# A change to a kernel

A Trainium2 kernel in Tile for eight cores. Each change is traced through the code before it is run; then its result is given, and at the end why.

## The inputs

From the reference program:

~~~python
kernel_name = 'mk_conv_preact_d4_conv_nhwc32_b369cd'
~~~

The reference program's inputs, by name, type and shape, before any split over the cores:

~~~text
x: bfloat16 [16, 224, 224, 32]
L0_conv_gamma: bfloat16 [32]
L0_conv_beta: bfloat16 [32]
L0_conv_moving_mean: bfloat16 [32]
L0_conv_moving_var: bfloat16 [32]
L1_conv_R_real: bfloat16 [32, 32, 32, 32]
L1_conv_R_imag: bfloat16 [32, 32, 32, 32]
L1_conv_W: bfloat16 [32, 32]
L1_conv_b: bfloat16 [32]
L2_conv_W: bfloat16 [7, 7, 1, 32]
L2_conv_b: bfloat16 [32]
L3_conv_R_real: bfloat16 [32, 32, 64, 64]
L3_conv_R_imag: bfloat16 [32, 32, 64, 64]
~~~

## The kernel

This version passes the check below.

~~~python
import math
import ml_dtypes
import numpy as np
import concourse.bass as bass
from concourse import mybir
from concourse.libnrt import (
    PhysicalAddress,
    get_dma_mask_from_physical,
    logical_to_physical_core_id,
)
from concourse.kernels.custom_comms.mesh import tile_mesh_alltoall_device
BF = mybir.dt.bfloat16
F32 = mybir.dt.float32
I32 = mybir.dt.int32
AL = mybir.AluOpType
AF = mybir.ActivationFunctionType
AX = mybir.AxisListType
GROUPS = [list(range(8))]
N = 224
J = 112
SCALES = (2, 4, 8, 16)
def input_shard_spec():
    ax = ("core_a", "core_b", "hbm")
    return {
        "x": (ax, None, None, None),
        "L1_conv_R_real": (None, None, ax, None),
        "L1_conv_R_imag": (None, None, ax, None),
        "L3_conv_R_real": (None, None, ax, None),
        "L3_conv_R_imag": (None, None, ax, None),
    }
def _row(t, r):
    if r < 56:
        h = 56 * t + r
    elif r < 59:
        h = 56 * t + r
    elif r < 62:
        h = 56 * t - 3 + (r - 59)
    else:
        return None
    return h if 0 <= h < N else None
def _in_row(u, p):
    if u == 0:
        return p if p < 123 else None
    if p < 112:
        return 112 + p
    return 101 + (p - 112) if p < 123 else None
def _zero_sum(m):
    b = m.astype(ml_dtypes.bfloat16).astype(np.float64)
    ulp = 2.0 ** (np.floor(np.log2(np.maximum(np.abs(b), 1e-30))) - 7)
    for k in range(1, m.shape[1]):
        used = set()
        for _ in range(40):
            e = b[:, k].sum()
            ok = [i for i in range(len(b)) if i not in used and ulp[i, k] <= abs(e) * 1.5 and b[i, k] != 0]
            if not ok or abs(e) < 1e-6:
                break
            i = min(ok, key=lambda i: abs(abs(e) - ulp[i, k]) + abs(b[i, k] - np.sign(e) * ulp[i, k] - m[i, k]) * 0.3)
            v = b[i, k] - np.sign(e) * ulp[i, k]
            if abs(e - np.sign(e) * ulp[i, k]) >= abs(e):
                break
            b[i, k] = float(np.float32(v).astype(ml_dtypes.bfloat16))
            used.add(i)
    return b
ALPHA2 = N / 256.0
def _consts():
    c = {}
    h = np.arange(N)
    s = 1.0 / 16.0
    for name, K in (("1", 32), ("3", 64)):
        a = np.arange(K)
        ang = 2 * np.pi * ((np.outer(h, a)) % N) / N
        Fm = np.stack([np.cos(ang) * s, -np.sin(ang) * s], -1).reshape(N, 2 * K)
        Fm = _zero_sum(Fm)
        Ft = np.zeros((128, 4, 2 * K))
        for q in range(2):
            for t in range(4):
                Ft[64 * q:64 * q + 56, t] = Fm[56 * t:56 * t + 56]
        c["F" + name] = Ft.reshape(128, -1)
        k = np.arange(K)[:, None]
        D = np.cos(np.pi * (h[None] + 0.5) * k / N) * np.where(k == 0, 1.0, math.sqrt(2.0)) / 16.0
        D = _zero_sum(D.T).T
        Dj = np.zeros((128, 2, K))
        for q in range(2):
            Dj[:J, q] = D[:, q::2].T
        c["D" + name] = Dj.reshape(128, -1)
        Dm = np.zeros((128, 2, J))
        for q in range(2):
            Dm[:K, q] = D[:, q::2]
        c["M" + name] = Dm.reshape(128, -1)
        w = np.where(a == 0, 1.0, 2.0)
        Gm = np.stack([np.cos(ang) * w * s, -np.sin(ang) * w * s], -1).reshape(N, 2 * K)
        if name == "1":
            G = np.zeros((128, 4, 64))
            for t in range(4):
                for r in range(64):
                    hh = _row(t, r)
                    if hh is not None:
                        G[:2 * K, t, r] = Gm[hh]
        else:
            G = np.zeros((128, 2, 128))
            for u in range(2):
                for t2 in range(2):
                    G[:, u, 64 * t2:64 * t2 + 56] = Gm[112 * u + 56 * t2:112 * u + 56 * t2 + 56].T
        c["G" + name] = G.reshape(128, -1)
    B = np.zeros((128, 4, 4, 64))
    sel = np.zeros((128, 4, 64))
    for t in range(4):
        for p in range(128):
            hi = _in_row(t // 2, p)
            if hi is None:
                continue
            for r in range(64):
                ho = _row(t, r)
                if ho is None:
                    continue
                sel[p, t, r] = hi == ho
                for k, sc in enumerate(SCALES):
                    lo = (sc - 1) // 2
                    B[p, t, k, r] = -lo <= hi - ho <= sc - 1 - lo
    c["B"] = B.reshape(128, -1)
    c["S"] = sel.reshape(128, -1)
    IK = np.zeros((128, 2, 64))
    for k, d in enumerate((-1.5, -0.5, 0.5, 1.5)):
        IK[64 * (k % 2):64 * (k % 2) + 64, k // 2] = np.eye(64) * d / (5 * math.log(2.0))
    c["IK"] = IK.reshape(128, -1)
    c["I"] = np.eye(128)
    S3 = np.zeros((128, 2, 64))
    S3[:64, 0] = np.eye(64)
    S3[64:, 1] = np.eye(64)
    c["S3"] = S3.reshape(128, -1)
    own = np.zeros((128, 1))
    own[0:56] = 1
    own[64:120] = 1
    c["own"] = own
    A = np.zeros((128, 56, 128))
    for ho in range(56):
        for par in range(2):
            for r in range(62):
                hi = r if r < 59 else r - 62
                dh = hi - ho + 3
                if 0 <= dh < 7:
                    A[par * 7 + dh, ho, par * 64 + r] = 1
    bf = np.concatenate([c[k] for k in ("F1", "F3", "D1", "D3", "M1", "M3", "G1", "G3", "B", "S", "IK", "I", "S3", "own")], 1)
    offs, o = {}, 0
    for k in ("F1", "F3", "D1", "D3", "M1", "M3", "G1", "G3", "B", "S", "IK", "I", "S3", "own"):
        offs[k] = (o, c[k].shape[1])
        o += c[k].shape[1]
    f = {}
    p = np.arange(128)
    f["I"] = np.eye(128)
    f["one"] = np.ones((128, 128))
    ch = np.arange(32)
    f["M32"] = ((p[:, None] % 32) // 2 == ch[None] // 2) / (2.0 * N * N)
    f["M16"] = ((p[:, None] % 32) // 2 == np.arange(16)[None]) * 1.0
    f["M16c"] = (p[:, None] // 8 == np.arange(16)[None]) * 1.0
    f["m4"] = (p[:, None] % 4 == np.arange(4)[None]) * 1.0
    f["sgn"] = np.where((p // 32) % 2 == 0, 1.0, -1.0)[:, None]
    mk = np.ones((128, 2))
    for q in range(2):
        mk[64 * q + 59:64 * q + 62, 0] = 0
        mk[64 * q + 56:64 * q + 59, 1] = 0
    f["edge"] = mk
    f["own"] = own
    f["eps"] = np.full((128, 1), 1e-7)
    ff = np.concatenate([f[k] for k in f], 1).astype(np.float32)
    foffs, o = {}, 0
    for k in f:
        foffs[k] = (o, f[k].shape[1])
        o += f[k].shape[1]
    return bf.astype(ml_dtypes.bfloat16), offs, ff, foffs, A[:14].reshape(14, -1).astype(ml_dtypes.bfloat16)
def kernel(tc, ins, outs):
    nc = tc.nc
    PS = bass.MemoryType.PSUM
    out = outs[0]
    pid = nc.sync.partition_id()
    pida = nc.scalar.partition_id()
    bfc, bo, f32c, fo, a_np = _consts()
    cb_d = nc.inline_tensor(bfc, name="cbf")
    cf_d = nc.inline_tensor(f32c, name="cf32")
    a_d = nc.inline_tensor(a_np, name="cband")
    V, S, T, P = nc.vector, nc.scalar, nc.tensor, nc.gpsimd
    ENG = [0]
    def mm(o, l, r, start=True, stop=True, pos=None):
        kw = {} if pos is None else {"tile_position": pos}
        T.matmul(o, l, r, start=start, stop=stop, **kw)
    def evac(o, i, eng=None):
        ENG[0] += 1
        if eng == "v" or (eng is None and ENG[0] % 2):
            V.tensor_copy(o, i)
        else:
            S.copy(o, i)
    with tc.tile_pool(name="const", bufs=1) as cp, tc.tile_pool(name="big", bufs=4, space=PS) as pb, tc.tile_pool(name="stat", bufs=2) as st, tc.tile_pool(name="dram", bufs=1, space=bass.MemoryType.DRAM) as dp:
        cb = cp.tile([128, bfc.shape[1]], BF, name="cb")
        cf = cp.tile([128, f32c.shape[1]], F32, name="cf")
        nc.scalar.dma_start(cb[:], cb_d[:])
        nc.scalar.dma_start(cf[:], cf_d[:])
        def cbv(k):
            o, n = bo[k]
            return cb[:, o:o + n]
        def cfv(k):
            o, n = fo[k]
            return cf[:, o:o + n]
        Ib = cbv("I")
        If = cfv("I")
        one = cfv("one")
        Bm = cbv("B").rearrange("p (t k r) -> p t k r", t=4, k=4)
        Sm = cbv("S").rearrange("p (t r) -> p t r", t=4)
        eps = cfv("eps")
        def rsqrt(dst, v, n, name):
            t_ = st.tile([128, n], F32, name="rs" + name)
            yi = dst[:].bitcast(I32)
            V.tensor_scalar(yi, v[:].bitcast(I32), 1, None, AL.logical_shift_right)
            V.tensor_scalar(yi, yi, -1, 0x5F375A00, AL.mult, AL.add)
            for _ in range(3):
                V.tensor_tensor(t_[:], dst[:], dst[:], AL.mult)
                V.tensor_tensor(t_[:], t_[:], v[:], AL.mult)
                V.tensor_scalar(t_[:], t_[:], -0.5, 1.5, AL.mult, AL.add)
                V.tensor_tensor(dst[:], dst[:], t_[:], AL.mult)
        X = [None, None]
        Xv = [None, None]
        XL = 32 * 4 * J
        def alloc_X(s, pool, **kw):
            X[s] = pool.tile([128, XL + 16], BF, name=f"X{s}", **kw)
            Xv[s] = X[s][:, :XL].rearrange("p (c t j) -> p c t j", c=32, t=4)
            V.memset(X[s][:, XL:], 0.0)
        alloc_X(0, cp)
        par = cp.tile([128, 4, 32], BF, name="par")
        for i, k in enumerate(("gamma", "beta", "moving_mean", "moving_var")):
            nc.gpsimd.dma_start(par[:, i, :], ins["L0_conv_" + k][:].unsqueeze(0).broadcast_to([128, 32]))
        Gc = cp.tile([128, 32], F32, name="Gc")
        Bc = cp.tile([128, 32], F32, name="Bc")
        gv = cp.tile([128, 32], F32, name="gv")
        V.tensor_scalar(gv[:], par[:, 3, :], 1e-3, None, AL.add)
        rsqrt(Gc, gv, 32, "G")
        V.tensor_tensor(Gc[:], Gc[:], par[:, 0, :], AL.mult)
        V.tensor_tensor(Bc[:], Gc[:], par[:, 2, :], AL.mult)
        V.tensor_tensor(Bc[:], par[:, 1, :], Bc[:], AL.subtract)
        bL1 = cp.tile([32, 1], BF, name="bL1")
        nc.gpsimd.dma_start(bL1[:], ins["L1_conv_b"][:].unsqueeze(1))
        b2 = cp.tile([128, 32], BF, name="b2")
        nc.gpsimd.dma_start(b2[:], ins["L2_conv_b"][:].unsqueeze(0).broadcast_to([128, 32]))
        b2s = cp.tile([128, 32], F32, name="b2s")
        V.tensor_scalar(b2s[:], b2[:], 2.25, None, AL.mult)
        wb = cp.tile([128, 128], BF, name="wb")
        w4 = cp.tile([128, 32], BF, name="w4")
        nc.gpsimd.dma_start(w4[:], ins["L1_conv_W"][:, :].unsqueeze(1).broadcast_to([32, 4, 32]))
        V.tensor_tensor(
            wb[:].rearrange("p (c t) -> p c t", t=4),
            w4[:].unsqueeze(2).broadcast_to([128, 32, 4]),
            cfv("m4").unsqueeze(1).broadcast_to([128, 32, 4]),
            AL.mult,
        )
        w1 = cp.tile([32, 32], BF, name="w1")
        nc.gpsimd.dma_start(w1[:], ins["L1_conv_W"][:, :])
        WT = cp.tile([32, 32], BF, name="WT")
        pw1 = pb.tile([32, 32], BF, name="pw1", tag="big")
        T.transpose(pw1[:], w1[:], Ib[0:32, 0:32])
        V.tensor_copy(WT[:], pw1[:])
        BD = cp.tile([128, 128], BF, name="BD")
        pw = pb.tile([128, 128], BF, name="pw", tag="big")
        T.transpose(pw[:], wb[:], Ib)
        V.tensor_copy(BD[:], pw[:])
        def rstd(mean, ex2, n, name):
            var = st.tile([128, n], F32, name="var" + name)
            V.tensor_tensor(var[:], mean, mean, AL.mult)
            V.tensor_tensor(var[:], ex2, var[:], AL.subtract)
            V.tensor_scalar(var[:], var[:], 0.0, 1e-5, AL.max, AL.add)
            r = st.tile([128, n], F32, name="r" + name)
            rsqrt(r, var, n, name)
            return var, r
        def L0_load(s, tag, eng):
            xin = mp.tile([128, 2, N, 32], BF, name=f"xin{s}", tag=tag)
            for u in range(2):
                for qt in range(4):
                    wsl = slice(56 * qt, 56 * qt + 56)
                    eng.dma_start(xin[0:112, u, wsl, :], ins["x"][s, 112 * u:112 * u + 112, wsl, :])
                lo = (112, 101)[u]
                eng.dma_start(xin[112:123, u], ins["x"][s, lo:lo + 11])
            return xin
        def L0_stats(s, xin, pool):
            gs = pb.tile([128, 2, 512], F32, name="gp", tag="big")
            gp, sp = gs[:, 0, 0:128], gs[:, 1, 0:1]
            n = 0
            for u in range(2):
                for b in range(56):
                    blk = xin[0:112, u, 4 * b:4 * b + 4, :].rearrange("p w c -> p (w c)")
                    mm(gp, blk, blk, start=n == 0, stop=n == 111)
                    mm(sp, blk, cbv("own")[0:1, :].broadcast_to([112, 1]) if False else onesb[0:112, :], start=n == 0, stop=n == 111)
                    n += 1
            s2 = pool.tile([128, 2], F32, name="s2")
            junk = pool.tile([128, 128], F32, name="junk")
            V.scalar_tensor_tensor(junk[:], gp, 1.0, If, AL.mult, AL.mult, accum_out=s2[:, 1:2])
            V.tensor_copy(s2[:, 0:1], sp)
            tmp = pool.tile([128, 64], F32, name="tmps")
            for k in range(2):
                V.tensor_scalar(tmp[:, 32 * k:32 * k + 32], cfv("M32"), s2[:, k:k + 1], None, AL.mult)
            tot = pb.tile([128, 64], F32, name="tot", tag="big")
            mm(tot[:], one, tmp[:])
            tots = pool.tile([128, 64], F32, name="tots")
            V.tensor_copy(tots[:], tot[:])
            mean = tots[:, 0:32]
            var, r = rstd(mean, tots[:, 32:64], 32, "0")
            ext = pool.tile([128, 64], F32, name="ext")
            V.memset(ext[:], 0.0)
            xq = xin[0:112].rearrange("p u (q w) c -> p (u q) (w c)", q=4)
            tr = [pool.tile([128, 1792], BF, name="tr%d" % k) for k in range(2)]
            OPS = (AL.max, AL.min)
            for i in range(1, 8):
                for k, op in enumerate(OPS):
                    V.tensor_tensor(tr[k][0:112], xq[:, 0] if i == 1 else tr[k][0:112], xq[:, i], op)
            w = 28
            while w >= 7:
                for k, op in enumerate(OPS):
                    a = tr[k]
                    V.tensor_tensor(a[0:112, 0:32 * w], a[0:112, 0:32 * w], a[0:112, 32 * w:64 * w], op)
                w //= 2
            for k, op in enumerate(OPS):
                V.tensor_reduce(
                    ext[0:112, 32 * k:32 * k + 32], tr[k][0:112, 0:224].rearrange("p (w c) -> p c w", c=32), AX.X, op
                )
            et = pb.tile([64, 128], F32, name="et", tag="big")
            T.transpose(et[:, 0:112], ext[0:112, :], If[0:112, 0:112])
            ev = pool.tile([64, 1], F32, name="ev")
            V.tensor_reduce(ev[0:32], et[0:32, 0:112], AX.X, AL.max)
            V.tensor_reduce(ev[32:64], et[32:64, 0:112], AX.X, AL.min)
            dg = pool.tile([64, 64], F32, name="dg")
            V.tensor_scalar(dg[:], If[0:64, 0:64], ev[:], None, AL.mult)
            eb = pb.tile([128, 64], F32, name="eb", tag="big")
            mm(eb[:], one[0:64, :], dg[:])
            nx = pool.tile([128, 64], F32, name="nx")
            for k in range(2):
                V.tensor_tensor(nx[:, 32 * k:32 * k + 32], eb[:, 32 * k:32 * k + 32], mean, AL.subtract)
                V.tensor_tensor(nx[:, 32 * k:32 * k + 32], nx[:, 32 * k:32 * k + 32], r[:], AL.mult)
            mx = pool.tile([128, 1], F32, name="mx")
            mn = pool.tile([128, 1], F32, name="mn")
            V.tensor_reduce(mx[:], nx[:, 0:32], AX.X, AL.max)
            V.tensor_reduce(mn[:], nx[:, 32:64], AX.X, AL.min)
            di = pool.tile([128, 1], F32, name="di")
            V.tensor_tensor(di[:], mx[:], mn[:], AL.subtract)
            V.tensor_scalar(di[:], di[:], 1e-7, None, AL.add)
            V.reciprocal(di[:], di[:])
            mn2 = pool.tile([128, 1], F32, name="mn2")
            V.tensor_scalar(mn2[:], mn[:], 1.0 + 2e-6, None, AL.mult)
            Ac = pool.tile([128, 32], F32, name="Ac")
            V.tensor_scalar(Ac[:], r[:], di[:], None, AL.mult)
            tau = pool.tile([128, 32], F32, name="tau")
            V.reciprocal(tau[:], r[:])
            V.tensor_scalar(tau[:], tau[:], mn2[:], None, AL.mult)
            V.tensor_tensor(tau[:], tau[:], mean, AL.add)
            return tau, Ac
        def L0_main(s, xin, tau, Ac, pool, cgs):
            for cg in cgs:
                for ci in range(4):
                    c = 4 * cg + ci
                    V.tensor_scalar(
                        zr[0:123, ci, :, 8:232], xin[0:123, :, :, c], tau[0:123, c:c + 1], Ac[0:123, c:c + 1], AL.subtract, AL.mult
                    )
                z = zr[0:123].rearrange("p c u w -> p (c u) w")
                ss = [pool.tile([128, 8, 240], BF, name="s%dt" % k, bufs=2) for k in (2, 4, 8)]
                s2, s4, s8 = [x[0:123] for x in ss]
                V.tensor_tensor(s2[:, :, 0:239], z[:, :, 0:239], z[:, :, 1:240], AL.add)
                V.tensor_tensor(s4[:, :, 1:238], s2[:, :, 0:237], s2[:, :, 2:239], AL.add)
                s16 = pool.tile([128, 8, 240], BF, name="s16t", bufs=1)[0:123]
                P.tensor_tensor(s8[:, :, 3:236], s4[:, :, 1:234], s4[:, :, 5:238], AL.add)
                P.tensor_tensor(s16[:, :, 7:232], s8[:, :, 3:228], s8[:, :, 11:236], AL.add)
                sv = [x.rearrange("p (c u) w -> p c u w", u=2) for x in (s2, s4, s8, s16)]
                Ls = []
                for kp in range(2):
                    L = pool.tile([128, 2, 4, 4, J], BF, name="L", bufs=3)
                    for q in range(2):
                        for u in range(2):
                            m = pb.tile([128, 2, 512], F32, name="m", tag="big")
                            for t2 in range(2):
                                for k2 in range(2):
                                    k = 2 * kp + k2
                                    o = 8 + q
                                    mm(
                                        m[64 * k2:64 * k2 + 64, t2, 0:448],
                                        Bm[0:123, 2 * u + t2, k, :],
                                        sv[k][:, :, u, o:o + 223:2],
                                        pos=(0, 64 * k2),
                                    )
                            S.activation(
                                L[:, q, :, 2 * u:2 * u + 2, :].rearrange("p c t j -> p t c j"),
                                m[:, :, 0:448].rearrange("p t (c j) -> p t c j", c=4),
                                AF.Ln,
                                bias=eps[:, 0:1],
                            )
                    Ls.append(L)
                for ch in range(2):
                    nm = pb.tile([128, 2, 512], F32, name="nm", tag="big")
                    for b in range(2):
                        ci = 2 * ch + b
                        c = 4 * cg + ci
                        for kp in range(2):
                            for q in range(2):
                                mm(
                                    nm[64 * q:64 * q + 64, b, 0:448],
                                    DG[:, c, kp, :],
                                    Ls[kp][:, q, ci].rearrange("p t j -> p (t j)"),
                                    start=kp == 0,
                                    stop=False,
                                    pos=(0, 64 * q),
                                )
                        for t in range(4):
                            for q in range(2):
                                mm(
                                    nm[64 * q:64 * q + 64, b, t * J:(t + 1) * J],
                                    Sm[0:123, t, :],
                                    xin[0:123, t // 2, q:q + 223:2, c],
                                    start=False,
                                    stop=t == 3,
                                    pos=(0, 64 * q),
                                )
                        dst = X[s][:, 448 * c:448 * c + 448]
                        if b == 0:
                            V.tensor_scalar(dst, nm[:, b, 0:448], Bc[:, c:c + 1], None, AL.add)
                        else:
                            S.activation(dst, nm[:, b, 0:448], AF.Identity, bias=Bc[:, c:c + 1])
        onesb = cp.tile([128, 1], BF, name="onesb")
        V.memset(onesb[:], 1.0)
        with tc.tile_pool(name="main", bufs=1, reuse_waits="tile") as mp:
            W = [None]
            def sumsq(s, name):
                acc = st.tile([128, 16], F32, name="acc")
                for g in range(16):
                    xs_ = X[s][:, 896 * g:896 * g + 896]
                    if g % 2 == 0:
                        sq = mp.tile([128, 896], BF, name="sqA", tag="sqA")
                        S.activation(sq[:], xs_, AF.Square, accum_out=acc[:, g:g + 1])
                    else:
                        sq = mp.tile([128, 896], BF, name="sqV", tag="sqV")
                        V.scalar_tensor_tensor(sq[:], xs_, 1.0, xs_, AL.mult, AL.mult, accum_out=acc[:, g:g + 1])
                accm = st.tile([128, 16], F32, name="accm")
                V.tensor_scalar(accm[:], acc[:], cfv("own"), 1.0 / (2.0 * N * N), AL.mult, AL.mult)
                return accm
            def finish(accm, lhs, sums, name):
                tot = pb.tile([128, 32], F32, name="gtot", tag="big")
                mm(tot[:, 0:16], lhs, sums)
                mm(tot[:, 16:32], one, accm[:])
                tots = st.tile([128, 32], F32, name="gtots")
                V.tensor_copy(tots[:], tot[:])
                _, r = rstd(tots[:, 0:16], tots[:, 16:32], 16, "g" + name)
                return tots[:, 0:16], r
            def gstats(s, name):
                accm = sumsq(s, name)
                ps = pb.tile([128, 32], F32, name="gst", tag="big")
                own = cbv("own")
                for g in range(16):
                    for b in range(7):
                        mm(ps[:, g:g + 1], X[s][:, 896 * g + 128 * b:896 * g + 128 * b + 128], own, start=b == 0, stop=b == 6)
                sv = st.tile([128, 16], F32, name="sv")
                V.tensor_scalar(sv[:], ps[:, 0:16], 1.0 / (2.0 * N * N), None, AL.mult)
                return finish(accm, one, sv[:], name)
            def perpart(v, name, mk="M16"):
                j = st.tile([128, 16], F32, name="pj")
                o = st.tile([128, 1], F32, name=name)
                V.scalar_tensor_tensor(j[:], v, 1.0, cfv(mk), AL.mult, AL.mult, accum_out=o[:])
                return o
            def fwd(s, L, K, gl):
                accm = sumsq(s, L)
                Fm = cbv("F" + L).rearrange("p (t a) -> p t a", t=4)
                Dv = cbv("D" + L).rearrange("p (q k) -> p q k", q=2)
                Tt = mp.tile([128, 2, 2 * K, 32], BF, name="Tt", tag="T")
                nch = 512 // (2 * K)
                for cc in range(32 // nch):
                    tp = pb.tile([128, 2, 512], F32, name="tp", tag="big")
                    for ci in range(nch):
                        c = cc * nch + ci
                        for t in range(4):
                            for q in range(2):
                                base = (c * 4 + t) * J
                                mm(
                                    tp[:, q, ci * 2 * K:(ci + 1) * 2 * K],
                                    X[s][64 * q:64 * q + 56, base:base + 128],
                                    Fm[64 * q:64 * q + 56, t, :],
                                    start=t == 0,
                                    stop=t == 3,
                                    pos=(64 * q, 0),
                                )
                    for q in range(2):
                        evac(
                            Tt[0:J, q, :, cc * nch:(cc + 1) * nch].rearrange("p a c -> p c a"),
                            tp[0:J, q, :].rearrange("p (c a) -> p c a", c=nch),
                        )
                Vs = (mp if L == "1" else W[0]).tile([128, 8, gl * K], BF, name="Vs" + L, tag="Vs" + L, bufs=2)
                Vf = Vs[:].rearrange("p d f -> p (d f)")
                G = K // 2
                gpt = min(G, 1024 // K)
                for gg in range(G // gpt):
                    vp = pb.tile([128, 2, 512], F32, name="vp", tag="big")
                    vf = vp[:].rearrange("p b f -> p (b f)")
                    for gi in range(gpt):
                        g = gg * gpt + gi
                        for q in range(2):
                            mm(
                                vf[:, gi * K:gi * K + K],
                                Tt[0:J, q, 4 * g:4 * g + 4, :].rearrange("p a c -> p (a c)"),
                                Dv[0:J, q, :],
                                start=q == 0,
                                stop=q == 1,
                            )
                    if gg == 0:
                        dc = st.tile([32, 1], F32, name="dc")
                        V.tensor_copy(dc[:], vf[0:32, 0:1])
                        sums = st.tile([32, 16], F32, name="sums")
                        V.tensor_scalar(sums[:], cfv("M16")[0:32], dc[:], 128.0 / (N * N), AL.mult, AL.mult)
                        mean, r = finish(accm, one[0:32], sums[:], L)
                        rp = perpart(r[:], "rp" + L)
                        rpc = perpart(r[:], "rpc" + L, "M16c")
                        mpp = perpart(mean, "mp" + L)
                        rm = st.tile([128, 1], F32, name="rm" + L)
                        V.tensor_tensor(rm[:], rp[:], mpp[:], AL.mult)
                        V.tensor_scalar(rp[:], rp[:], ALPHA2 ** -2, None, AL.mult)
                    V.tensor_scalar(Vf[:, gg * gpt * K:(gg + 1) * gpt * K], vf[:, 0:gpt * K], rp[:], None, AL.mult)
                    if gg == 0:
                        rms = st.tile([128, 1], F32, name="rms" + L)
                        V.tensor_scalar(rms[:], rm[:], N / ALPHA2, None, AL.mult)
                        V.tensor_scalar(Vf[0:32, 0:1], vf[0:32, 0:1], rp[0:32], rms[0:32], AL.mult, AL.subtract)
                Vr = (mp if L == "1" else W[0]).tile([128, 8, gl * K], BF, name="Vr" + L, tag="Vr" + L, bufs=2)
                tile_mesh_alltoall_device(tc, Vr[:], Vs[:], replica_groups=GROUPS)
                return rpc, rm, Vr
            def mix(s, L, K, gl, Rq, Vr):
                npair = gl * K
                Yr = (mp if L == "1" else W[0]).tile([128, 8, npair], BF, name="Yr" + L, tag="Vs" + L, bufs=2)
                ppt = min(npair, 128)
                for h in range(npair // ppt):
                    yp = pb.tile([128, 2, 512], F32, name="yp", tag="big")
                    yf = yp[:].rearrange("p b f -> p (b f)")
                    for pi in range(ppt):
                        pr = h * ppt + pi
                        for k2 in range(2):
                            sl = slice(64 * k2, 64 * k2 + 64)
                            mm(yf[sl, 8 * pi:8 * pi + 8], Rq[sl, pr, :], Vr[sl, :, pr], pos=(64 * k2, 64 * k2))
                    evac(
                        Yr[:, :, h * ppt:(h + 1) * ppt],
                        yf[:, 0:8 * ppt].rearrange("p (r i) -> p i r", i=8),
                    )
                Y = (mp if L == "1" else W[0]).tile([128, 8, npair], BF, name="Y" + L, tag="Vr" + L, bufs=2)
                tile_mesh_alltoall_device(tc, Y[:], Yr[:], replica_groups=GROUPS)
                return Y
            def inv_u(s, L, K, Y):
                G = K // 2
                Yg = Y[:].rearrange("p d (g k) -> p (d g) k", k=K)
                Yt = mp.tile([128, 32, 2 * K], BF, name="Yt", tag="R1")
                gpt = 8
                for gg in range(G // gpt):
                    yp = pb.tile([128, 8, 128], BF, name="ytp", tag="big")
                    for gi in range(gpt):
                        T.transpose(yp[0:K, gi, :], Yg[:, gg * gpt + gi, :], Ib)
                    evac(
                        Yt[0:K, :, gg * gpt * 4:(gg + 1) * gpt * 4].rearrange("p i a -> p a i"),
                        yp[0:K].rearrange("p g (a i) -> p (g a) i", i=32),
                    )
                U = mp.tile([128, 32, 224], BF, name="U", tag="T")
                Mv = cbv("M" + L)
                for i4 in range(8):
                    up = pb.tile([128, 2, 512], F32, name="up", tag="big")
                    for ii in range(4):
                        i = 4 * i4 + ii
                        mm(up[0:2 * K, ii // 2, (ii % 2) * 224:(ii % 2) * 224 + 224], Yt[0:K, i, :], Mv[0:K, :], pos=(0, 0))
                    evac(
                        U[0:2 * K, 4 * i4:4 * i4 + 4, :].rearrange("p (b i) w -> p b (i w)", b=2),
                        up[0:2 * K, :, 0:448],
                    )
                return U
            def build_R(L, K, gl):
                npair = gl * K
                Rq = (mp if L == "1" else W[0]).tile([128, npair, 64], BF, name="Rq" + L, tag="R" + L)
                re, im = ins[f"L{L}_conv_R_real"], ins[f"L{L}_conv_R_imag"]
                for g in range(gl):
                    for v, order in enumerate(((re, im), (im, re))):
                        rn = W[0].tile([128, 32, K], BF, name="rn", tag="xT", bufs=2)
                        for k2 in range(2):
                            for ri in range(2):
                                p0 = 64 * k2 + 32 * ri
                                nc.sync.dma_start(
                                    rn[p0:p0 + 32], order[ri][:, :, 2 * g + k2, :].rearrange("i j b -> j i b")
                                )
                        dst = Rq[:, g * K:(g + 1) * K, 32 * v:32 * v + 32]
                        src = rn[:].rearrange("p i b -> p b i")
                        if v == 0:
                            S.activation(dst, src, AF.Copy, scale=cfv("sgn")[:, 0:1])
                        else:
                            V.tensor_copy(dst, src)
                return Rq
            def build_band():
                ws = cp.tile([14, 4, 2, 32], BF, name="ws")
                V.memset(ws[:], 0.0)
                at = mp.tile([14, 56, 128], BF, name="at", tag="T")
                nc.sync.dma_start(at[:].rearrange("p a b -> p (a b)"), a_d[:])
                for par_ in range(2):
                    for q in range(2):
                        for s4 in range(4):
                            dw = 2 * (s4 - 2 + q) + par_ - q + 3
                            if 0 <= dw < 7:
                                nc.sync.dma_start(ws[7 * par_:7 * par_ + 7, s4, q, :], ins["L2_conv_W"][:, dw, 0, :])
                band = mp.tile([128, 256, 64], BF, name="band", tag="xinB")
                P.memset(band[:, :, 56:64], 0.0)
                for h4 in range(14):
                    bp = pb.tile([128, 4, 256], F32, name="bp", tag="big")
                    for hh in range(4):
                        mm(bp[:, hh, :], at[:, 4 * h4 + hh, :], ws[:].rearrange("p s q c -> p (s q c)"))
                    evac(band[:, :, 4 * h4:4 * h4 + 4].rearrange("p m h -> p h m"), bp[:])
                return band
            def inv1(s, rp, rm, U):
                G1 = cbv("G1").rearrange("p (t r) -> p t r", t=4)
                BDs = st.tile([128, 128], BF, name="BDs")
                V.tensor_scalar(BDs[:], BD[:], rp[:], None, AL.mult)
                for jb in range(7):
                    tp = pb.tile([128, 16, 128], BF, name="xtp", tag="big")
                    for ji in range(16):
                        j = 16 * jb + ji
                        T.transpose(tp[:, ji, :], X[s][:, j:j + 127 * J + 1:J], Ib)
                    xT = W[0].tile([128, 16, 128], BF, name="xT", tag="xT", bufs=2)
                    evac(xT[:], tp[:], "s")
                    for j8 in range(2):
                        j0 = 16 * jb + 8 * j8
                        vp = pb.tile([128, 2, 512], F32, name="v1", tag="big")
                        vv = vp[:].rearrange("p b (c t j) -> p b c t j", c=32, t=4)
                        for b in range(2):
                            for ji in range(4):
                                mm(vv[:, b, :, :, ji], xT[:, 8 * j8 + 4 * b + ji, :], BDs[:], start=ji == 0, stop=False)
                        for b in range(2):
                            for t in range(4):
                                for q in range(2):
                                    j1 = q * J + j0 + 4 * b
                                    mm(
                                        vv[64 * q:64 * q + 64, b, :, t, :],
                                        G1[0:64, t, :],
                                        U[0:64, :, j1:j1 + 4],
                                        start=False,
                                        stop=t == 3,
                                        pos=(0, 64 * q),
                                    )
                        for b in range(2):
                            j1 = j0 + 4 * b
                            xv = X[s][:, :XL].rearrange("p (x j) -> p x j", j=J)[:, :, j1:j1 + 4]
                            V.scalar_tensor_tensor(
                                xv, vp[:, b].rearrange("p (x j) -> p x j", j=4), 0.0, xv, AL.max, AL.add
                            )
            def betafix(Y, rm):
                rmb = st.tile([128, 1], BF, name="rmb")
                V.tensor_copy(rmb[:], rm[:])
                pbt = pb.tile([32, 1], F32, name="pbt", tag="big")
                mm(pbt[:], WT[:], rmb[0:32, :], pos=(0, 0))
                bt = st.tile([32, 1], F32, name="bt")
                V.tensor_tensor(bt[:], bL1[:], pbt[:], AL.subtract)
                V.tensor_scalar(bt[:], bt[:], N / ALPHA2, None, AL.mult)
                V.tensor_scalar(Y[0:32, 0, 0:1], Y[0:32, 0, 0:1], bt[:], None, AL.add)
            def L2(s, band):
                mean, r = gstats(s, "2")
                sc = st.tile([128, 16], F32, name="sc2")
                V.tensor_scalar(sc[:], r[:], 2.25, None, AL.mult)
                for cg in range(4):
                    xm = W[0].tile([128, 8, 4, 116], BF, name="xm", tag="mid", bufs=2)
                    P.memset(xm[:, :, :, 0:2], 0.0)
                    P.memset(xm[:, :, :, 114:116], 0.0)
                    for c2 in range(4):
                        g = 4 * cg + c2
                        cs = slice(2 * c2, 2 * c2 + 2)
                        src = Xv[s][:, 2 * g:2 * g + 2]
                        mg = mean[:, g:g + 1]
                        V.tensor_scalar(xm[:, cs, 1:3, 2:114], src[:, :, 1:3], mg, None, AL.subtract)
                        for e, t in enumerate((0, 3)):
                            V.tensor_scalar(
                                xm[:, cs, t, 2:114], src[:, :, t], mg, cfv("edge")[:, e:e + 1], AL.subtract, AL.mult
                            )
                    for c4 in range(2):
                        y = W[0].tile([128, 4, 4 * J], BF, name="y2", tag="xT", bufs=2)
                        for cp2 in range(2):
                            cv = pb.tile([128, 2, 512], F32, name="cv", tag="big")
                            for b in range(2):
                                c8 = 4 * c4 + 2 * cp2 + b
                                c = 8 * cg + c8
                                for s4 in range(4):
                                    for q in range(2):
                                        pofs = s4 - 2 + q
                                        mm(
                                            cv[64 * q:64 * q + 64, b, 0:448],
                                            band[:, (s4 * 2 + q) * 32 + c, :],
                                            xm[:, c8, :, 2 + pofs:2 + pofs + J],
                                            start=s4 == 0,
                                            stop=s4 == 3,
                                            pos=(0, 64 * q),
                                        )
                                S.activation(
                                    y[:, 2 * cp2 + b, :],
                                    cv[:, b, 0:448],
                                    AF.Relu,
                                    bias=b2s[:, c:c + 1],
                                    scale=sc[:, c // 2:c // 2 + 1],
                                )
                        x0 = 3584 * cg + 1792 * c4
                        xv = X[s][:, x0:x0 + 1792]
                        V.tensor_tensor(xv, xv, y[:].rearrange("p c f -> p (c f)"), AL.add)
            stage = dp.tile([8, 7, 112, 1792], BF, name="stage")
            def out_piece(s, U, pc, O):
                u, w0 = pc // 4, 56 * (pc % 4)
                G3 = cbv("G3").rearrange("p (u r) -> p u r", u=2)
                S3 = cbv("S3").rearrange("p (q r) -> p q r", q=2)
                for bs in ((0, 1), (2, 3)):
                    bs = [b for b in bs if 8 * b < 28]
                    op = pb.tile([128, 2, 512], F32, name="op", tag="big")
                    blk = []
                    for bi, b in enumerate(bs):
                        nj = min(8, 28 - 8 * b)
                        ov = op[:, bi, 0:64 * nj].rearrange("p (j q c) -> p j q c", j=nj, q=2)
                        blk.append((ov, w0 // 2 + 8 * b, nj))
                    for ov, j0, nj in blk:
                        for q in range(2):
                            mm(
                                ov[:, :, q, :],
                                G3[:, u, :],
                                U[:, :, q * J + j0:q * J + j0 + nj].rearrange("p c j -> p j c"),
                                start=q == 0,
                                stop=False,
                            )
                    for ov, j0, nj in blk:
                        for q in range(2):
                            for t2 in range(2):
                                mm(
                                    ov[64 * t2:64 * t2 + 64, :, q, :],
                                    S3[:, q, :],
                                    Xv[s][:, :, 2 * u + t2, j0:j0 + nj].rearrange("p c j -> p j c"),
                                    start=False,
                                    stop=q == 1,
                                    pos=(0, 64 * t2),
                                )
                    n = sum(64 * x[2] for x in blk)
                    evac(
                        O[:, 16 * bs[0]:16 * bs[0] + n // 32, :].rearrange("p w c -> p (w c)"),
                        op[:].rearrange("p b f -> p (b f)")[:, 0:n],
                    )
            def store_own(s, pc, O):
                u, w0 = pc // 4, 56 * (pc % 4)
                for t2 in range(2):
                    r0 = 112 * u + 56 * t2
                    nc.scalar.dma_start(
                        out[s, r0:r0 + 56, w0:w0 + 56, :].rearrange("h w c -> h (w c)"),
                        O[64 * t2:64 * t2 + 56].rearrange("p w c -> p (w c)"),
                        cond=pida == 0,
                    )
            def send(cc, sem, dsts, srcs, first, sync):
                for di, src in enumerate(srcs):
                    for arm in tc.SwitchCoreId([mybir.EngineType.Pool], n=128):
                        lg = arm.logical
                        me = lg % 8
                        if me == 0:
                            if first and di == 0:
                                cc.wait_entry_barrier(synchronizes=sync)
                            continue
                        dst = logical_to_physical_core_id(lg - me, arm.node_id_4, trn_type="TRN2")
                        pa_ = PhysicalAddress.from_phys(dst)
                        mask = get_dma_mask_from_physical(int(arm) % 128, dst)
                        NENG[me] = bin(mask).count("1")
                        cc.remote_dma(
                            dsts(me - 1, di),
                            src,
                            remote_sem=sem,
                            pid=pa_.pnc,
                            routing_id=pa_.rid,
                            dma_engine_mask=mask,
                        )
            def arrive(cc, sem, acq, n=1):
                for arm in tc.SwitchCoreId([mybir.EngineType.Pool], n=128):
                    if arm.logical % 8 == 0:
                        cc.wait_inc(sem, 2 * n * sum(NENG[1:]), acquire=acq)
            def halves(O):
                return [O[64 * t2:64 * t2 + 56].rearrange("p w c -> p (w c)") for t2 in range(2)]
            def L3_out_dram(s, U):
                with tc.collective(replica_groups=GROUPS, shared_outs=[stage[:]], sems=4, stream="od") as cc:
                    for pc in range(8):
                        u, w0 = pc // 4, 56 * (pc % 4)
                        O = W[0].tile([128, 56, 32], BF, name="O", tag="xT", bufs=2)
                        out_piece(s, U, pc, O)
                        store_own(s, pc, O)
                        send(
                            cc,
                            cc.sems[pc // 2],
                            lambda k, t2: stage[pc, k, 56 * t2:56 * t2 + 56, :],
                            halves(O),
                            pc == 0,
                            [stage[:]],
                        )
                    for pp in range(4):
                        arrive(cc, cc.sems[pp], [stage[2 * pp:2 * pp + 2]], 2)
                for pc in range(8):
                    u, w0 = pc // 4, 56 * (pc % 4)
                    nc.sync.dma_start(
                        out[2 + s:16:2, 112 * u:112 * u + 112, w0:w0 + 56, :].rearrange("k h w c -> k h (w c)"),
                        stage[pc],
                        cond=pid == 0,
                    )
            def L3_out_sbuf(s, U, pool, bufs):
                for pc in range(8):
                    u, w0 = pc // 4, 56 * (pc % 4)
                    O = pool.tile([128, 56, 32], BF, name="O", tag="O", bufs=3)
                    out_piece(s, U, pc, O)
                    store_own(s, pc, O)
                    sg = bufs[pc % len(bufs)]
                    with tc.collective(replica_groups=GROUPS, shared_outs=[sg[:, :, :]], sems=1, alternate_barrier_sems=True) as cc:
                        send(
                            cc,
                            cc.sems[0],
                            lambda k, t2: sg[64 * t2:64 * t2 + 56, k, :],
                            halves(O),
                            True,
                            [sg[:, :, :]],
                        )
                        arrive(cc, cc.sems[0], [sg[:, :, :]])
                    for t2 in range(2):
                        r0 = 112 * u + 56 * t2
                        nc.sync.dma_start(
                            out[2 + s:16:2, r0:r0 + 56, w0:w0 + 56, :].rearrange("k h w c -> h k (w c)"),
                            sg[64 * t2:64 * t2 + 56, :, :],
                            cond=pid == 0,
                        )
            NENG = [0] * 8
            f1, Y1, f3, Y3 = [None] * 2, [None] * 2, [None] * 2, [None] * 2
            xs = [L0_load(0, "xinA", nc.sync), None]
            with tc.tile_pool(name="phA", bufs=1) as pa:
                W[0] = pa
                DG = pa.tile([128, 32, 2, 64], BF, name="DG")
                zr = pa.tile([128, 4, 2, 240], BF, name="zr")
                P.memset(zr[:], 0.0)
                for c in range(32):
                    S.activation(DG[:, c].rearrange("p k r -> p (k r)"), cbv("IK"), AF.Copy, scale=Gc[:, c:c + 1])
                xs[1] = L0_load(1, "xinB", nc.scalar)
                ta = L0_stats(0, xs[0], pa)
                Rq1 = build_R("1", 32, 2)
                L0_main(0, xs[0], ta[0], ta[1], pa, range(0, 4))
                tb = L0_stats(1, xs[1], pa)
                L0_main(0, xs[0], ta[0], ta[1], pa, range(4, 8))
                alloc_X(1, mp, tag="xinA")
                f1[0] = fwd(0, "1", 32, 2)
                Y1[0] = mix(0, "1", 32, 2, Rq1, f1[0][2])
                L0_main(1, xs[1], tb[0], tb[1], pa, range(8))
            with tc.tile_pool(name="phB", bufs=1, reuse_waits="tile") as pB:
                W[0] = pB
                f1[1] = fwd(1, "1", 32, 2)
                band = build_band()
                Rq3 = build_R("3", 64, 4)
                Y1[1] = mix(1, "1", 32, 2, Rq1, f1[1][2])
                def stage1(s):
                    rpc, rm, _ = f1[s]
                    betafix(Y1[s], rm)
                    inv1(s, rpc, rm, inv_u(s, "1", 32, Y1[s]))
                stage1(0)
                L2(0, band)
                f3[0] = fwd(0, "3", 64, 4)
                stage1(1)
                Y3[0] = mix(0, "3", 64, 4, Rq3, f3[0][2])
                L2(1, band)
                L3_out_dram(0, inv_u(0, "3", 64, Y3[0]))
                f3[1] = fwd(1, "3", 64, 4)
                Y3[1] = mix(1, "3", 64, 4, Rq3, f3[1][2])
                U1 = inv_u(1, "3", 64, Y3[1])
            with tc.tile_pool(name="phC", bufs=1, reuse_waits="tile") as pC:
                sgs = [pC.tile([128, 7, 1792], BF, name=f"sg{i}") for i in range(2)]
                sgs = [t_[:] for t_ in sgs]
                sgs.append(mp.tile([128, 7, 1792], BF, name="sgB", tag="xinB")[:])
                sgs.append(X[0][:, 0:12544].rearrange("p (k f) -> p k f", k=7))
                L3_out_sbuf(1, U1, pC, sgs)
~~~

## The check

Each version is built for the chip and then run in the instruction-level simulator with its race detector on. The run must end, and the outputs must be finite and agree with the reference within bounds. A version can fail by a data race, a semaphore race, a deadlock, NaN or inf, wrong values, a read of memory that it has not written, or a refusal by the build. The simulator fills memory that was never written with NaN and refuses most reads of bytes that still belong to an earlier tile. Tile gives a tile its slot at its first write; tiles of one tag take their slots in the order in which the code first writes them, while other ready work may be reordered; a deadlock over slots is found when the kernel is built. The race detector takes semaphore waits and drains, with what follows from them, as order. Queue order serves between TensorE's matmuls and transposes, except in the row-tile case below; on another engine it does not order a compute instruction's write after an earlier compute instruction's read, whatever the distance. It also counts as data races, when nothing orders them, two engines on one PSUM bank and 32-partition quadrant, reads included; two matmuls from different row tiles of one tiling mode into one bank and quadrant; and two Pool instructions in which different Q7 cores both read or both write the same 16 partitions, the cores being counted from each operand's start partition. A wait on an engine's compute instruction covers its earlier compute instructions. Most reads of SBUF or PSUM bytes last written under another tensor's name are refused, padding included.

## Change 1, to the kernel above

~~~diff
--- before.py
+++ after.py
@@ -270,14 +270,15 @@
             return var, r
         def L0_load(s, tag, eng):
             xin = mp.tile([128, 2, N, 32], BF, name=f"xin{s}", tag=tag)
+            yield xin
             for u in range(2):
                 for qt in range(4):
                     wsl = slice(56 * qt, 56 * qt + 56)
                     eng.dma_start(xin[0:112, u, wsl, :], ins["x"][s, 112 * u:112 * u + 112, wsl, :])
                 lo = (112, 101)[u]
                 eng.dma_start(xin[112:123, u], ins["x"][s, lo:lo + 11])
-            return xin
-        def L0_stats(s, xin, pool):
+            yield xin
+        def L0_stats(s, xin, pool, hold=None):
             gs = pb.tile([128, 2, 512], F32, name="gp", tag="big")
             gp, sp = gs[:, 0, 0:128], gs[:, 1, 0:1]
             n = 0
@@ -308,6 +309,10 @@
             for i in range(1, 8):
                 for k, op in enumerate(OPS):
                     V.tensor_tensor(tr[k][0:112], xq[:, 0] if i == 1 else tr[k][0:112], xq[:, i], op)
+                if hold is not None and i == 4:
+                    V.tensor_copy(
+                        hold[0:112, :, 0:N:56, 0], tr[0][0:112, 0:8].rearrange("p (u q) -> p u q", u=2)
+                    )
             w = 28
             while w >= 7:
                 for k, op in enumerate(OPS):
@@ -413,10 +418,7 @@
                                     pos=(0, 64 * q),
                                 )
                         dst = X[s][:, 448 * c:448 * c + 448]
-                        if b == 0:
-                            V.tensor_scalar(dst, nm[:, b, 0:448], Bc[:, c:c + 1], None, AL.add)
-                        else:
-                            S.activation(dst, nm[:, b, 0:448], AF.Identity, bias=Bc[:, c:c + 1])
+                        V.tensor_scalar(dst, nm[:, b, 0:448], Bc[:, c:c + 1], None, AL.add)
         onesb = cp.tile([128, 1], BF, name="onesb")
         V.memset(onesb[:], 1.0)
         with tc.tile_pool(name="main", bufs=1, reuse_waits="tile") as mp:
@@ -425,7 +427,7 @@
                 acc = st.tile([128, 16], F32, name="acc")
                 for g in range(16):
                     xs_ = X[s][:, 896 * g:896 * g + 896]
-                    if g % 2 == 0:
+                    if g % (4 if name == "1" and s == 0 else 2) == 0:
                         sq = mp.tile([128, 896], BF, name="sqA", tag="sqA")
                         S.activation(sq[:], xs_, AF.Square, accum_out=acc[:, g:g + 1])
                     else:
@@ -542,7 +544,10 @@
             def inv_u(s, L, K, Y):
                 G = K // 2
                 Yg = Y[:].rearrange("p d (g k) -> p (d g) k", k=K)
-                Yt = mp.tile([128, 32, 2 * K], BF, name="Yt", tag="R1")
+                if L == "1":
+                    Yt = W[0].tile([128, 32, 2 * K], BF, name="Yt1", tag="xT", bufs=2)
+                else:
+                    Yt = mp.tile([128, 32, 2 * K], BF, name="Yt3", tag="R1")
                 gpt = 8
                 for gg in range(G // gpt):
                     yp = pb.tile([128, 8, 128], BF, name="ytp", tag="big")
@@ -603,11 +608,11 @@
                         mm(bp[:, hh, :], at[:, 4 * h4 + hh, :], ws[:].rearrange("p s q c -> p (s q c)"))
                     evac(band[:, :, 4 * h4:4 * h4 + 4].rearrange("p m h -> p h m"), bp[:])
                 return band
-            def inv1(s, rp, rm, U):
+            def inv1(s, rp, U, jbs):
                 G1 = cbv("G1").rearrange("p (t r) -> p t r", t=4)
                 BDs = st.tile([128, 128], BF, name="BDs")
                 V.tensor_scalar(BDs[:], BD[:], rp[:], None, AL.mult)
-                for jb in range(7):
+                for jb in jbs:
                     tp = pb.tile([128, 16, 128], BF, name="xtp", tag="big")
                     for ji in range(16):
                         j = 16 * jb + ji
@@ -818,7 +823,7 @@
                         )
             NENG = [0] * 8
             f1, Y1, f3, Y3 = [None] * 2, [None] * 2, [None] * 2, [None] * 2
-            xs = [L0_load(0, "xinA", nc.sync), None]
+            xs = [list(L0_load(0, "xinA", nc.sync))[0], None]
             with tc.tile_pool(name="phA", bufs=1) as pa:
                 W[0] = pa
                 DG = pa.tile([128, 32, 2, 64], BF, name="DG")
@@ -826,8 +831,10 @@
                 P.memset(zr[:], 0.0)
                 for c in range(32):
                     S.activation(DG[:, c].rearrange("p k r -> p (k r)"), cbv("IK"), AF.Copy, scale=Gc[:, c:c + 1])
-                xs[1] = L0_load(1, "xinB", nc.scalar)
-                ta = L0_stats(0, xs[0], pa)
+                ld1 = L0_load(1, "xinB", nc.sync)
+                xs[1] = next(ld1)
+                ta = L0_stats(0, xs[0], pa, hold=xs[1])
+                next(ld1)
                 Rq1 = build_R("1", 32, 2)
                 L0_main(0, xs[0], ta[0], ta[1], pa, range(0, 4))
                 tb = L0_stats(1, xs[1], pa)
@@ -838,21 +845,27 @@
                 L0_main(1, xs[1], tb[0], tb[1], pa, range(8))
             with tc.tile_pool(name="phB", bufs=1, reuse_waits="tile") as pB:
                 W[0] = pB
-                f1[1] = fwd(1, "1", 32, 2)
-                band = build_band()
-                Rq3 = build_R("3", 64, 4)
-                Y1[1] = mix(1, "1", 32, 2, Rq1, f1[1][2])
-                def stage1(s):
+                def stage1(s, parts):
                     rpc, rm, _ = f1[s]
                     betafix(Y1[s], rm)
-                    inv1(s, rpc, rm, inv_u(s, "1", 32, Y1[s]))
-                stage1(0)
+                    U = inv_u(s, "1", 32, Y1[s])
+                    for part in parts:
+                        inv1(s, rpc, U, part)
+                        yield
+                for _ in stage1(0, [range(7)]):
+                    pass
+                band = build_band()
+                f1[1] = fwd(1, "1", 32, 2)
                 L2(0, band)
+                Y1[1] = mix(1, "1", 32, 2, Rq1, f1[1][2])
+                Rq3 = build_R("3", 64, 4)
                 f3[0] = fwd(0, "3", 64, 4)
-                stage1(1)
+                st1 = stage1(1, [range(0, 3), range(3, 7)])
+                next(st1)
                 Y3[0] = mix(0, "3", 64, 4, Rq3, f3[0][2])
+                next(st1)
+                L3_out_dram(0, inv_u(0, "3", 64, Y3[0]))
                 L2(1, band)
-                L3_out_dram(0, inv_u(0, "3", 64, Y3[0]))
                 f3[1] = fwd(1, "3", 64, 4)
                 Y3[1] = mix(1, "3", 64, 4, Rq3, f3[1][2])
                 U1 = inv_u(1, "3", 64, Y3[1])
~~~

### Trace

1. The diff in order.
 - `L0_load` becomes a generator that yields `xin` before and after its ten DMAs.
 - `L0_stats` gains `hold`: at `i == 4` a Vector copy of `tr[0][0:112, 0:8]` goes into `hold[0:112, :, 0:N:56, 0]`.
 - `L0_main` evacuates both banks of `nm` on Vector.
 - `sumsq` uses modulus 4 for name "1", s = 0.
 - `inv_u` puts `Yt1` in phB tag "xT" (bufs 2); `Yt3` stays in main tag "R1".
 - `inv1` takes `U` and `jbs`.
 - `xs[0]` comes from `list(...)[0]`, and `xs[1]` loads on sync in two steps.
 - phB is reordered: stage1(0), band, fwd(1,"1"), L2(0), mix(1,"1"), Rq3, fwd(0,"3"), half of stage1(1), mix(0,"3"), the other half, L3_out_dram(0), L2(1), the rest.

2. Generators. `list(L0_load(0, ...))` runs the body to its end, and element 0 is the tile. For s = 1, `next(ld1)` stops before any DMA. The second `next(ld1)` issues all ten and stops at the last yield. Nothing is left unissued before `tb = L0_stats(1, xs[1], pa)`.

3. The hold copy. The destination is 112 partitions, u = 2, and w in {0, 56, 112, 168}: shape [112, 2, 4]. The source is 8 columns viewed as [112, 2, 4], bf16 in SBUF on Vector, which is legal. At i = 4 `tr[0]` has been written in full, 1792 columns. Does the marker survive in `xin`? Slab qt covers w from 56qt to 56qt+55, so each marker (u, 56qt, 0) lies inside exactly one later DMA, `eng.dma_start(xin[0:112, u, wsl, :], ...)`. All eight markers are overwritten, and Tile sees each overlap as write after write, so each of those DMAs waits for the copy. The two `112:123` DMAs do not touch the markers, so they need no wait on it. The i = 5 update of `tr[0]` after the copy's read is a write-after-read on one tile, which Tile also tracks.

4. Could this hold close a cycle? The copy needs xin0, loaded by sync DMAs that come earlier in the code. The xin1 DMAs then sit on sync behind those, and the `rn` loads of `build_R("1")` follow. No Vector instruction up to the copy needs xin1 or Rq1. The chain runs one way. xinB has no earlier occupant.

5. `L0_main`. Both b = 0 and b = 1 now run `V.tensor_scalar(dst, nm[:, b, 0:448], Bc[:, c:c + 1], None, AL.add)`. There is one PSUM tensor input and a pointer scalar, with bf16 output into SBUF. It is the same arithmetic as Identity with bias. The remaining accessors of `nm` are TensorE and Vector, ordered by Tile.

6. `sumsq`. For s = 0, name "1": g = 0, 4, 8, 12 go to ScalarE and the other twelve to Vector. Every column of `acc` is still written once. `gstats` passes "2" and keeps modulus 2.

7. Tag "R1" of main. Rq1 must live until `mix(1, "1", ...)`, now after stage1(0). Would the Yt of stage1(0) wait on it for ever? In that place it would, but Yt for L "1" now uses `W[0]`, tag "xT". The next R1 tile is `Yt3` in `inv_u(0, "3", ...)`, coded after mix(1,"1"). No wait points backwards.

8. Tag "xT" in phB, two slots. Bytes per partition: Yt1 32·64·2 = 4096; xT 16·128·2 = 4096; rn 32·64·2 = 4096; y2 3584; O 3584. The tag does not grow. In stage1(0), Yt1 takes one slot; `U` is finished by matmuls reading `Yt[0:K, i, :]`; xT for jb = 0 takes the other slot, and jb = 1 takes Yt1's slot after its last read. Only partitions 0–31 of Yt1 are written, and only `0:K` = 0:32 is read. Each later xT and rn tile is written on all 128 partitions (rn by four groups at 0, 32, 64, 96). The order is then y2 of L2(0), rn of Rq3, Yt1, xT, O, y2. No tile in it is needed after its successors' successor.

9. Tag "T", one slot. The order is Tt(0,"1"), U(0), at, Tt(1,"1"), Tt(0,"3"), U(1), U(0,"3"), Tt(1,"3"), U1. The delicate one is U(1), held across the yield. Between the two `next(st1)` calls only `mix(0, "3", ...)` runs, and it uses Yr3, Y3 and PSUM "big", never T. U(0,"3") is first written after the second half has been coded. This closes by code order.

10. The split inv1. Ranges 0–2 and 3–6 cover jb = 0..6. Trip jb reads `X[s][:, j:j + 127 * J + 1:J]` for j = 16jb..16jb+15 and writes the same j columns afterwards, so the halves are disjoint. `BDs` is rebuilt from the same `rpc`; betafix runs once. The `rpc1` and `rm1` tiles have two buffers, one per sample, and no third is made before stage1(1) ends.

11. Vs1 and Vr1, two slots each. Vr1 holds Vr(0), Y1[0], Vr(1), Y1[1]. Y1[0] is now consumed by stage1(0) before fwd(1,"1"), which relaxes the demand. Vr3 holds Vr(0), Y3[0], then Vr(1) and Y3[1], as the code reads them.

12. Data order. stage1(0) updates X[0] after fwd(0,"1") has read it; L2(0), fwd(0,"3") and L3_out_dram(0) then follow. For X[1]: fwd(1,"1"), both stage1 halves, L2(1), fwd(1,"3"). Both sequences keep the mathematical order. `band` in xinB comes after xin1's last read in phA and lasts to L2(1); `sgB` comes later still.

13. Collectives. The order remains alltoall fwd0, mix0, fwd1, mix1, fwd3_0, mix3_0, the stage collective, then fwd3_1 and mix3_1, identical on every core. What is new is that L2(1) follows L3_out_dram, so its y2 tiles take slots that the last two O tiles held while remote DMAs read them. Already inside the collective, O for pc = 2 reuses pc = 0's slot behind its sends, so source completion is part of the tile's release; the library's internals are not printed. Pool's `arrive` waits need only other cores' sends, which do not depend on L2(1).

14. Space: phB keeps its tags and sizes, and phA adds no tile. Evac parity shifts nowhere illegal: each source is PSUM, each destination SBUF, and both engines may take either role.

15. Weighing. No traced step leads to a failure. The riskiest new access is the marker write into `hold`, closed by the eight slab DMAs that overwrite it under a tracked dependency. Next are the y2 writes over O's slots, where the release carries the order. The forecast is that the version passes, with residual doubt over the unprinted collective code.

Verdict before the run: it passes the check (chance of passing: 86 in 100).

### Result

The version passed the check.

## Why change 1 passed

A near version deadlocked:

~~~text
concourse.bass_interp.DeadlockException: Deadlock detected!
Tile Yt_3277 (needed by I-3287, InstTensorCopy from kernel.py::191) is waiting for a slot of tag 'R1' of pool 'main' (bufs=1); all of that tag's slots are held by Rq1_541.
Tile xm_4721 (needed by I-4722, InstMemset from kernel.py::659) is waiting for a slot of tag 'mid' of pool 'phB' (bufs=2); all of that tag's slots are held by xm_4531, xm_4626.
If the tiles on a line above must be live at the same time, raise bufs= for their tag or give some of them another tag.
Core 0, ins I-3300, InstMatmult from kernel.py::185 deadlocked waiting for instruction I-3287, InstTensorCopy from kernel.py::191 to complete in instruction I-3300
[cut]
~~~

From that version to this one:

~~~diff
--- before.py
+++ after.py
@@ -545,5 +545,8 @@
                 G = K // 2
                 Yg = Y[:].rearrange("p d (g k) -> p (d g) k", k=K)
-                Yt = mp.tile([128, 32, 2 * K], BF, name="Yt", tag="R1")
+                if L == "1":
+                    Yt = W[0].tile([128, 32, 2 * K], BF, name="Yt1", tag="xT", bufs=2)
+                else:
+                    Yt = mp.tile([128, 32, 2 * K], BF, name="Yt3", tag="R1")
                 gpt = 8
                 for gg in range(G // gpt):
~~~

The place closest to breaking is the slot of main tag "R1" (one slot). Rq1 holds it until its last reader, `Y1[1] = mix(1, "1", 32, 2, Rq1, f1[1][2])`, and this change moves `stage1(0, ...)` and `L2(0, band)` ahead of that call.

In the near version `inv_u` put every Yt in "R1". Its message names this: Yt_3277 waits for a slot "held by Rq1_541", and matmul I-3300 waits for the copy I-3287 that needs Yt.

Likely closing of the ring, which the message cuts: the U matmuls need Yt; `U` takes the single slot of tag "T" before `at` and the Tt of `fwd(1, "1", ...)`; `mix(1, ...)`, the release of Rq1, needs that fwd. The xm line is likely a consequence, since the two earlier xm tiles await TensorE convolutions.

Here `Yt1` comes from `W[0]`, tag "xT" (`bufs=2`), whose earlier occupants in the phase are finished without it. `Yt3` stays in "R1", but `inv_u(0, "3", ...)` is written after `mix(1, "1", ...)`. Before the change, stage1(0) followed that mix, so a Yt in "R1" was safe.

The deciding rule, that tiles of one tag are first written in code order, comes from the check's statement.

On a chip. No chip run of this version is shown, and a pass in the simulator leaves that open.

The trace in hindsight. The forecast was right. Step 7 decided it: it asks whether Yt would wait on Rq1 for ever, answers "In that place it would", and closes with tag "xT"; it does not follow the rest of the ring through tag "T".

Step 13 has a false point: "Pool's `arrive` waits need only other cores' sends". By default `cc.wait_inc` executes nothing and holds no engine; here core 0's later accesses to the `acquire=` buffers wait. The conclusion stands. Step 13 rests on unprinted library internals for the O slots; the pass settles that doubt for the simulator only.

Recounted and true: 4096 bytes for Yt1, xT and rn; 3584 for y2 and O; four ScalarE and twelve Vector groups; eight markers.

To carry over. When a phase is moved ahead of the last reader of a tile in a one-slot tag, check whether the moved code allocates from that tag, and whether the reader needs a slot of another tag that the moved code must release first.
